# A change to a kernel

A Trainium2 kernel in raw Bass. Each change is traced through the code before it is run; then its result is given, and at the end why.

## The inputs

From the reference program:

~~~python
kernel_name = 'mk_sandwich_d1_jaxref_r4_c14b80'
_drawn_inputs = setup_inputs
def setup_inputs(seed: int=0):
    np.random.seed(seed)
    _w = jnp.asarray
    def _L0_attn_setup():
        import jax, jax.numpy as jnp
        import numpy as np
        D_MODEL = 256
        N_HEADS = 16
        HEAD_DIM = D_MODEL // N_HEADS
        MAX_LEN = 512
        BATCH = 2
        SEQ = 512
        key = jax.random.key(seed)
        ks = jax.random.split(key, 10)
        s = 1.0 / np.sqrt(D_MODEL)
        inp = {'x': jax.random.normal(ks[0], (BATCH, SEQ, D_MODEL), dtype=jnp.float32), 'Wq': jax.random.uniform(ks[1], (D_MODEL, D_MODEL), jnp.float32, -s, s), 'bq': jax.random.uniform(ks[2], (D_MODEL,), jnp.float32, -s, s), 'Wk': jax.random.uniform(ks[3], (D_MODEL, D_MODEL), jnp.float32, -s, s), 'bk': jax.random.uniform(ks[4], (D_MODEL,), jnp.float32, -s, s), 'Wv': jax.random.uniform(ks[5], (D_MODEL, D_MODEL), jnp.float32, -s, s), 'bv': jax.random.uniform(ks[6], (D_MODEL,), jnp.float32, -s, s), 'Wo': jax.random.uniform(ks[7], (D_MODEL, D_MODEL), jnp.float32, -s, s), 'bo': jax.random.uniform(ks[8], (D_MODEL,), jnp.float32, -s, s), 'rel_emb': jax.random.normal(ks[9], (MAX_LEN * 2 - 1, HEAD_DIM), dtype=jnp.float32)}
        return inp
    _L0_attn_in = _L0_attn_setup()
    def _L0_ffn_setup():
        import jax, jax.numpy as jnp
        import numpy as np
        B, S, D = (8, 1024, 256)
        E, R, K = (6, 16, 2)
        key = jax.random.key(seed)
        ks = jax.random.split(key, 9)
        sc = 0.02
        return {'x': jax.random.normal(ks[0], (B, S, D), jnp.float32), 'base_W': jax.random.normal(ks[1], (D, D), jnp.float32) * sc, 'base_b': jax.random.normal(ks[2], (D,), jnp.float32) * sc, 'shared_A': jax.random.normal(ks[3], (R, D), jnp.float32) * sc, 'shared_B': jax.random.normal(ks[4], (D, R), jnp.float32) * sc, 'routed_A': jax.random.normal(ks[5], (E, R, D), jnp.float32) * sc, 'routed_B': jax.random.normal(ks[6], (E, D, R), jnp.float32) * sc, 'router_W': jax.random.normal(ks[7], (E, D), jnp.float32) * sc, 'router_b': jax.random.normal(ks[8], (E,), jnp.float32) * sc}
    _L0_ffn_in = _L0_ffn_setup()
    _d = {'L0_attn_x': _L0_attn_in['x'], 'L0_attn_Wq': _L0_attn_in['Wq'], 'L0_attn_bq': _L0_attn_in['bq'], 'L0_attn_Wk': _L0_attn_in['Wk'], 'L0_attn_bk': _L0_attn_in['bk'], 'L0_attn_Wv': _L0_attn_in['Wv'], 'L0_attn_bv': _L0_attn_in['bv'], 'L0_attn_Wo': _L0_attn_in['Wo'], 'L0_attn_bo': _L0_attn_in['bo'], 'L0_attn_rel_emb': _L0_attn_in['rel_emb'], 'L0_ffn_base_W': _L0_ffn_in['base_W'], 'L0_ffn_base_b': _L0_ffn_in['base_b'], 'L0_ffn_shared_A': _L0_ffn_in['shared_A'], 'L0_ffn_shared_B': _L0_ffn_in['shared_B'], 'L0_ffn_routed_A': _L0_ffn_in['routed_A'], 'L0_ffn_routed_B': _L0_ffn_in['routed_B'], 'L0_ffn_router_W': _L0_ffn_in['router_W'], 'L0_ffn_router_b': _L0_ffn_in['router_b']}
    _x0 = _d['L0_attn_x']
    _d['L0_attn_x'] = jax.random.normal(jax.random.fold_in(jax.random.key(seed), 1), (16, 1024, 256), dtype=_x0.dtype)
    del _x0
    return _d
def setup_inputs(seed=0):
    import zlib
    import numpy as np
    out = dict(_drawn_inputs(seed))
    spreads = {}
    factors = {}
    for name, (base, spread) in spreads.items():
        noise = np.random.default_rng([zlib.crc32(name.encode()), seed]).standard_normal(out[name].shape)
        drawn = base * np.exp(spread * noise) if base else spread * noise
        out[name] = jnp.asarray(drawn.astype(out[name].dtype))
    for name, factor in factors.items():
        out[name] = (out[name] * factor).astype(out[name].dtype)
    return out
~~~

## The kernel

This version passes the check below. Parts that the changes do not touch are left out, as marked.

~~~python
from contextlib import ExitStack
import numpy as np
import concourse.bass as bass
from concourse import mybir
B, L, D = 16, 1024, 256
H, HD = 16, 16
MAX_LEN = 512
NREL = 2 * MAX_LEN - 1
E, R = 6, 16
P = 128
NT = B * L // P
TPB = L // P
JC = L // P
NJP = JC // 2
IW = 32
NI = P // IW
# ... lines 17 to 22 stand in the diff
NU = 2 * L
NA = R + E * R
# ... lines 25 to 31 stand in the diff
                    shAT, shBT, roAT, roBT, rtT, rtb, out):
    f32, f16 = mybir.dt.float32, mybir.dt.float16
    ALU = mybir.AluOpType
    ACT = mybir.ActivationFunctionType
    AX = mybir.AxisListType
    qk_s = nc.dram_tensor("qk_s", (2, 2, B + 1, D, L), f16, kind="Internal").ap()
    v_s = nc.dram_tensor("v_s", ((B + 1) * TPB, P, H * 32), f32, kind="Internal").ap()
    t_s = nc.dram_tensor("t_s", (2, HD, NU + 1), f16, kind="Internal").ap()
    tw_s = nc.dram_tensor("tw_s", (3 * HD, NU), f16, kind="Internal").ap()
    ctx = ExitStack()
    with ctx:
        def sb(name, shape, dt=f32):
            return ctx.enter_context(nc.sbuf_tensor(name, shape, dt))
# ... lines 45 to 53 stand in the diff
        one = sb("one", [P, 1])
        w_q = sb("w_q", [P, 2, D])
        w_k = sb("w_k", [P, 2, D])
# ... lines 57 to 61 left out
        w_q2 = sb("w_q2", [P, 2, 2, D], f16)
        w_k2 = sb("w_k2", [P, 2, 2, D], f16)
        w_v2 = sb("w_v2", [P, 2, 2, D], f16)
        w_o2 = sb("w_o2", [P, 2, 2, D], f16)
        w_base2 = sb("w_base2", [P, 2, 2, D], f16)
        w_a2 = sb("w_a2", [P, 2, 2, NH], f16)
        w_b2 = sb("w_b2", [NA, 2, D], f16)
# ... lines 69 to 73 left out
        relf = sb("relf", [HD, NREL])
        tf = sb("tf", [HD, NU + 1])
        th = sb("th", [HD, NU + 1], f16)
        tl = sb("tl", [HD, NU + 1], f16)
# ... lines 78 to 89 stand in the diff
        nmin = sb("nmin", [P, H])
        dm = sb("dm", [P, NJP, H])
        wst = sb("wst", [P, NJP, H])
        wp = sb("wp", [P, NJP, H, 17])
        osum = sb("osum", [P, H, 17])
        rden = sb("rden", [P, H])
        o = sb("o", [P, H, HD])
        oT = sb("oT", [P, 2, P])
        oT2 = sb("oT2", [P, 2, 2, P], f16)
# ... lines 99 to 101 left out
        xT2 = sb("xT2", [P, 2, 2, P], f16)
# ... lines 103 to 152 left out
        hT2 = sb("hT2", [NA, 2, P], f16)
        osum2 = sb("osum2", [P, 2, H, 17])
        y20 = sb("y20", [P, D])
        y2 = sb("y2", [P, D])
        y2n = sb("y2n", [P, D])
        res = sb("res", [P, D])
# ... lines 159 to 167 stand in the diff
        s_tsplit = sem("s_tsplit")
        s_tst = sem("s_tst")
        s_tws = sem("s_tws")
        s_tw = [sem(f"s_tw{j}") for j in range(NJP)]
# ... lines 172 to 177 stand in the diff
        s_nm = sem("s_nm")
        s_shift = sem("s_shift")
        s_exp = sem("s_exp")
        s_pv = sem("s_pv")
        s_ot = sem("s_ot")
        s_ott = sem("s_ott")
        s_part = sem("s_part")
        s_dm = sem("s_dm")
        s_wst = sem("s_wst")
        s_wp = sem("s_wp")
# ... lines 188 to 193 left out
        s_nmtp = sem("s_nmtp")
        s_nmt = sem("s_nmt")
# ... lines 196 to 223 left out
        s_xT = sem("s_xT")
        s_qkp = sem("s_qkp")
        s_qkf = sem("s_qkf")
# ... lines 227 to 229 left out
        s_vf = sem("s_vf")
        s_v = sem("s_v")
        s_vst = sem("s_vst")
        s_nmr = sem("s_nmr")
# ... lines 234 to 240 left out
        s_y2n = sem("s_y2n")
        s_step = sem("s_step")
        N_CONST = 20 * 16
# ... lines 244 to 260 stand in the diff
            def const(dst, src):
                sp.dma_start(dst, src).then_inc(s_const, 16)
            def two(a):
                return a.rearrange("(c p) n -> p c n", p=P)
            sp.sem_inc(s_out, 16)
            const(relf[:, :], relT)
            for dst, src in ((w_q, wqT), (w_k, wkT), (w_v, wvT), (w_o, woT), (w_base, baseT)):
                const(dst[:, :, :], two(src))
# ... lines 269 to 276 left out
            for dst, src in ((b_v, bv), (b_o, bo), (b_base, base_b), (b_rt, rtb)):
# ... lines 278 to 280 left out
            sp.wait_ge(s_xn, 1)
            sp.dma_start(xin[:, :], x[P:2 * P, :]).then_inc(s_x, 16)
            sp.wait_ge(s_tsplit, 2)
            sp.dma_start(t_s[0], th[:, :]).then_inc(s_tst, 16)
            sp.dma_start(t_s[1], tl[:, :]).then_inc(s_tst, 16)
            sp.wait_ge(s_tst, 32)
            for k, part in enumerate(SPLIT_ST):
                sp.dma_start(tw_s[k * HD:(k + 1) * HD, :], t_s[part, :, 1:1 + NU]).then_inc(s_tws, 16)
            sp.wait_ge(s_tws, 3 * 16)
            def load_window(it, jp):
                u = (TPB - 1) * P - it * P + 2 * P * jp
                for c in range(2):
                    v = u + c * P
                    sp.dma_start(tw[c * HALF:c * HALF + 3 * HD, jp, :],
                                 tw_s[:, bass.ds(v, TWC)] if not isinstance(v, int)
                                 else tw_s[:, v:v + TWC]).then_inc(s_tw[jp], 16)
            def load_raw(b, it):
                for c in range(2):
# ... lines 299 to 305 stand in the diff
                        r = c * HALF + k * HD
                        src = qk_s[part, 1, b].rearrange("(h d) t -> d h t", d=HD)
                        j = (2 * jp + c) * P
                        sp.dma_start(ks[r:r + HD, :, jp, :], src[:, :, j:j + P]).then_inc(s_ks[jp], 16)
            def load_values(b, jp):
                n = b * TPB + 2 * jp
                src = v_s[n:n + 2] if isinstance(n, int) else v_s[bass.ds(n, 2)]
                sp.dma_start(vs[:, 2 * jp:2 * jp + 2, :, :].rearrange("p c h d -> p c (h d)"),
                             src.rearrange("c p f -> p c f")).then_inc(s_vs[jp], 16)
            def after(sem, value):
                sp.wait_ge(sem, value)
                sp.sem_inc(s_step, 1)
            def tile(b, it, att, proj, a, bb, new=False, last=False, end=False, wrap=False, first=False):
                t = b * TPB + it
                n = t + TPB
                if att:
                    if not first:
                        after(s_scores, t * NG)
                        load_window(it, NJP - 1)
# ... lines 325 to 334 stand in the diff
                        load_raw(b, it + 1)
                if a:
                    after(s_x1, t - 1)
                    row = (t - 1) * P
                    sp.dma_start(xr[:, :], x[row:row + P, :] if isinstance(row, int)
                                 else x[bass.ds(row, P), :]).then_inc(s_xr, 16)
                if new:
                    after(s_pv, t * NJP)
                    after(s_vst, n * 16)
                    load_values(b, NJP - 1)
                if att and not end:
                    nit = 0 if last else it + 1
                    after(s_scores, t * NG + NI)
                    load_window(nit, 0)
                    if last:
                        load_keys(b + 1, 0)
                if proj:
                    after(s_xn, n + 2)
                    row = it * P if wrap else (n + 2) * P
                    sp.dma_start(xin[:, :], x[row:row + P, :] if isinstance(row, int)
                                 else x[bass.ds(row, P), :]).then_inc(s_x, 16)
# ... lines 356 to 363 left out
                if proj:
                    after(s_qks, n + 1)
                    for part, src in ((0, qkh), (1, qkl)):
                        for sel in range(2):
                            dst = qk_s[part, sel, b + 1].rearrange("(c p) t -> p c t", p=P)
                            sp.dma_start(dst[:, :, it * P:it * P + P] if isinstance(it, int)
                                         else dst[:, :, bass.ds(it * P, P)],
                                         src[:, 2 * sel:2 * sel + 2, :]).then_inc(s_qkst, 16)
# ... lines 372 to 379 left out
                if proj:
                    after(s_v, n + 1)
                    dst = v_s[n] if isinstance(n, int) else v_s[bass.ds(n, 1)].rearrange("a p f -> (a p) f")
                    sp.dma_start(dst, vpad[:, :, :].rearrange("p h d -> p (h d)")).then_inc(s_vst, 16)
# ... lines 384 to 386 left out
                if bb:
                    after(s_res, t - 1)
                    row = (t - 2) * P
                    sp.dma_start(out[row:row + P, :] if isinstance(row, int)
                                 else out[bass.ds(row, P), :], res[:, :]).then_inc(s_out, 16)
            tile(-1, 0, False, True, False, False)
            with sp.Fori(1, TPB) as it:
                tile(-1, it, False, True, False, False)
            for jp in range(NJP):
                load_window(0, jp)
            sp.wait_ge(s_qkst, TPB * 64)
            load_raw(0, 0)
            load_keys(0, 0)
            sp.wait_ge(s_vst, TPB * 16)
            load_values(0, 0)
            for jp in range(1, NJP):
                load_keys(0, jp)
# ... lines 404 to 415 stand in the diff
                tile(b, TPB - 1, True, True, True, True, last=True, end=end, wrap=wrap or turn)
            with sp.Fori(1, B - 2) as b:
                batch(b)
            batch(B - 2, turn=True)
# ... lines 420 to 422 left out
            sp.wait_ge(s_out, NT * 16 + 16)
            sp.wait_ge(s_x, (NT + TPB + 1) * 16)
            sp.wait_ge(s_qkst, (NT + TPB) * 64)
            sp.wait_ge(s_vst, (NT + TPB) * 16)
        @block.gpsimd
        def _(pool):
# ... lines 429 to 459 stand in the diff
                return g.tensor_tensor(dst[:, :], ve[:, :], mhalf[:, :], ALU.pow)
            def split(two, whole, inc):
                g.tensor_tensor(two[0], whole, ones_like(whole), ALU.mult)
                pool.drain()
                g.tensor_tensor(two[1], whole, two[0], ALU.subtract).then_inc(inc, 1)
            def ones_like(x):
                return one[0:x.shape[0], :].to_broadcast(tuple(x.shape))
# ... lines 467 to 472 stand in the diff
                    g.tensor_copy(x1b[:, :], x1[:, :])
                if proj:
                    pool.wait_ge(s_xT, n + 1)
# ... lines 476 to 478 left out
                if a:
                    pool.wait_ge(s_wst, t)
                    pool.wait_ge(s_part, t * NJP)
                    g.tensor_tensor(wp[:, :, :, :].rearrange("p j h d -> p (j h) d"),
                                    parts[:, :, :, :].rearrange("p j h d -> p (j h) d"),
                                    wst[:, :, :].rearrange("p j (h a) -> p (j h) a", a=1)
                                    .to_broadcast((P, NJP * H, 17)), ALU.mult).then_inc(s_wp, 1)
                    pool.drain()
                    wf = wp[:, :, :, :].rearrange("p j h d -> p (j h d)")
                    o2 = osum2[:, :, :, :].rearrange("p j h d -> p (j h d)")
                    n2 = 2 * H * 17
                    g.tensor_tensor(o2, wf[:, 0:n2], wf[:, n2:2 * n2], ALU.add)
                    pool.drain()
                    g.tensor_tensor(osum[:, :, :].rearrange("p h d -> p (h d)"), o2[:, 0:n2 // 2],
                                    o2[:, n2 // 2:n2], ALU.add).then_inc(s_osum, 1)
                if proj:
                    pool.wait_ge(s_qkf, n + 1)
                    g.tensor_tensor(qkb[:, :, :], qkf[:, :, :],
                                    b_qk[:, :].rearrange("p (e a) -> p e a", a=1).to_broadcast((P, 4, P)), ALU.add)
                    pool.drain()
# ... lines 499 to 503 left out
                if proj:
                    pool.wait_ge(s_vst, n * 16)
                    pool.wait_ge(s_vf, n + 1)
                    g.tensor_tensor(vpad[:, :, 0:HD], vf[:, :].rearrange("p (h d) -> p h d", d=HD),
                                    b_v[:, :].rearrange("p (h d) -> p h d", d=HD), ALU.add).then_inc(s_v, 1)
# ... lines 509 to 522 left out
                    rstd(rs3, mv3, ve3).then_inc(s_rs3, 1)
                if a:
# ... lines 525 to 533 stand in the diff
                    g.tensor_tensor(res[:, :], y2n[:, :], x1b[:, :], ALU.add).then_inc(s_res, 1)
            pool.wait_ge(s_mv0, 1)
# ... lines 536 to 538 left out
        def _(pe):
            mm = nc.tensor.matmul
# ... lines 541 to 572 stand in the diff
                    for c in range(2):
                        for q in range(4):
                            h = 4 * col + q
                            last = mm(pw[32 * q:32 * q + 32, col * P:(col + 1) * P], vs[:, 2 * jp + c, h, :],
                                      prob[:, jp % 2, c, h, :], start=(c == 0), stop=(c == 1))
                return last
            def transpose_parts(stage):
                pe.wait_ge(s_ot, stage + 1)
                for col in range(4):
                    last = nc.tensor.transpose(pw[:, col * P:(col + 1) * P], ot[:, col, :], ident[:, :])
                last.then_inc(s_ott, 1)
            def transpose2(dst, src):
                for c in range(2):
                    last = nc.tensor.transpose(dst[:, c * P:(c + 1) * P], src[:, c * P:(c + 1) * P],
                                               ident[:, :])
                return last
            def product(dst, *pairs):
                steps = [(lhs(i), rhs(j)) for lhs, rhs in pairs for i, j in ((0, 0), (0, 1), (1, 0))]
                for m, (lhs, rhs) in enumerate(steps):
                    last = mm(dst, lhs, rhs, start=(m == 0), stop=(m == len(steps) - 1))
# ... lines 593 to 605 stand in the diff
                if g == 3 and b:
# ... lines 607 to 613 stand in the diff
                if g == 11 and a:
                    pe.wait_ge(s_oT2, t)
                    product(p_t, *both(oT2, w_o2)).then_inc(s_wo, 1)
                    return s_y0, t
                if g == 10 and b:
                    pe.wait_ge(s_hw, t - 1)
                    nc.tensor.transpose(p_n[0:NA, :], hw[:, :], ident[:, :]).then_inc(s_hTp, 1)
                    return s_hT, t - 1
                if g == 12 and b:
                    pe.wait_ge(s_hT2, t - 1)
                    product(p_t, *both(x1T2, w_base2), (lambda i: hT2[:, i, :], lambda j: w_b2[:, j, :]))\
                        .then_inc(s_y2p, 1)
                    return s_y20, t - 1
# ... lines 627 to 648 stand in the diff
                    if jp == 0:
                        pe.wait_ge(s_xn, n + 1)
                        transpose2(pw[:, 0:2 * P], xn).then_inc(s_xTp, 1)
                    elif jp == 1:
                        pe.wait_ge(s_xT2, n + 1)
                        for m, w in enumerate((w_q2, w_k2)):
                            for e in range(2):
                                last = product(pw[:, (2 * m + e) * P:(2 * m + e + 1) * P],
                                               *both(w, xT2, slice(e * P, (e + 1) * P)))
                        last.then_inc(s_qkp, 1)
# ... lines 659 to 693 stand in the diff
            A = nc.scalar.activation
            act.wait_ge(s_const, N_CONST)
            act.wait_ge(s_cdve, 1)
            def copy(dst, src):
                return A(dst, src, ACT.Copy)
            def exp(g, buf, count, free):
                jp, i = divmod(g, NI)
                act.wait_ge(s_shift, count)
                if not (isinstance(free, int) and free <= 0):
                    act.wait_ge(s_pv, free)
                A(prob[:, jp % 2, :, :, i * IW:(i + 1) * IW],
# ... lines 705 to 724 stand in the diff
                        act.wait_ge(s_hp, t - 1)
                        copy(hf[:, :], p_t[:, 0:NH]).then_inc(s_hf, 1)
                    if g == 10 and b:
                        act.wait_ge(s_hTp, t - 1)
                        copy(hT[:, :], p_n[0:NA, :]).then_inc(s_hT, 1)
                    if g == 11 and a:
                        act.wait_ge(s_wo, t)
                        copy(y0[:, :], p_t).then_inc(s_y0, 1)
# ... lines 733 to 768 stand in the diff
        def _(dve):
            v = nc.vector
            def stats(st, mv, src):
                v.bn_stats(st[:, :], src)
                dve.drain()
                return v.bn_aggr(mv[:, :], st[:, :])
            def normal(dst, src, mv, rs):
                return v.tensor_scalar(dst, src, mv[:, 0:1], rs[:, 0:1], ALU.subtract, ALU.mult)
            dve.wait_ge(s_const, N_CONST)
            stats(st0, mv0, xin[:, :]).then_inc(s_mv0, 1)
            v.tensor_scalar(w_k[:, :, :], w_k[:, :, :], HD ** -0.5, None, ALU.mult)
            v.tensor_scalar(b_qk[:, 2:4], b_qk[:, 2:4], HD ** -0.5, None, ALU.mult)
            dve.drain()
# ... lines 782 to 785 left out
            dve.drain()
# ... lines 787 to 794 left out
            v.tensor_copy(tf[:, 1 + MAX_LEN + NREL:NU + 1],
                          relf[:, NREL - 1:NREL].to_broadcast((HD, NU - MAX_LEN - NREL)))
            dve.drain()
            v.tensor_copy(th[:, :], tf[:, :]).then_inc(s_tsplit, 1)
            dve.drain()
            v.tensor_tensor(tl[:, :], tf[:, :], th[:, :], ALU.subtract).then_inc(s_tsplit, 1)
            dve.wait_ge(s_cpool, 1)
# ... lines 802 to 812 stand in the diff
                part = nm[:, jp % 2, i * IW:(i + 1) * IW]
# ... lines 814 to 823 stand in the diff
                    dve.drain()
                    v.tensor_tensor(dm[:, :, :], nmin[:, :].rearrange("p (a h) -> p a h", a=1)
                                    .to_broadcast((P, NJP, H)), nmt[:, :, :], ALU.subtract).then_inc(s_dm, 1)
                if g == 2 and proj:
                    dve.wait_ge(s_x, (n + 1) * 16)
                    stats(st0, mv0, xin[:, :]).then_inc(s_mv0, 1)
                if g == 3 and proj:
# ... lines 831 to 833 left out
                if g == 4 and b:
                    dve.wait_ge(s_hf, t - 1)
                    v.tensor_tensor(lg[:, :], hf[:, NA:NH], b_rt[:, :], ALU.add)
                    dve.drain()
                    v.tensor_reduce(nlm[:, :], lg[:, :], axis=AX.X, op=ALU.max, negate=True).then_inc(s_lg, 1)
                if g == 5 and b:
                    dve.wait_ge(s_eg, t - 1)
                    v.reciprocal(rg[:, :], gsum[:, :])
                    dve.drain()
                    v.tensor_scalar(gate[:, :], eg[:, :], rg[:, 0:1], None, ALU.mult)
                    ge = gate[:, :].rearrange("p (e a) -> p e a", a=1).to_broadcast((P, E, E))
                    gf = gate[:, :].rearrange("p (a f) -> p a f", a=1).to_broadcast((P, E, E))
                    dve.drain()
                    v.tensor_tensor(ceq[:, :, :], gf, ge, ALU.is_equal)
                    v.tensor_tensor(cgt[:, :, :], gf, ge, ALU.is_gt)
                if g == 6 and b:
                    dve.drain()
                    v.tensor_tensor(ceqt[:, :, :], ceq[:, :, :], tri[:, :, :], ALU.mult)
                    dve.drain()
# ... lines 853 to 859 stand in the diff
                    v.tensor_tensor(o[:, :, :], osum[:, :, 0:HD], rden[:, :].rearrange("p (h a) -> p h a", a=1)
                                    .to_broadcast((P, H, HD)), ALU.mult).then_inc(s_o, 1)
                if g == 7 and b:
                    dve.drain()
                    v.scalar_tensor_tensor(out=sw[:, :], in0=rank[:, :], scalar=2.0, in1=gate[:, :],
                                           op0=ALU.is_lt, op1=ALU.mult)
                    v.tensor_copy(hw[:, 0:R], hf[:, 0:R])
                if g == 8 and b:
                    dve.drain()
                    v.tensor_reduce(ssum[:, :], sw[:, :], axis=AX.X, op=ALU.add)
                    dve.drain()
                    v.tensor_scalar(ssume[:, :], ssum[:, :], 1e-6, None, ALU.add)
                if g == 9 and b:
                    dve.drain()
                    v.reciprocal(rss[:, :], ssume[:, :])
                    dve.drain()
                    v.tensor_scalar(swn[:, :], sw[:, :], rss[:, 0:1], None, ALU.mult)
                    dve.drain()
                    v.tensor_tensor(hw[:, R:NA].rearrange("p (e r) -> p e r", r=R),
                                    hf[:, R:NA].rearrange("p (e r) -> p e r", r=R),
                                    swn[:, :].rearrange("p (e a) -> p e a", a=1).to_broadcast((P, E, R)),
                                    ALU.mult).then_inc(s_hw, 1)
# ... lines 882 to 896 left out
                if g == 15 and a:
                    dve.wait_ge(s_rs2, t)
# ... lines 899 to 908 stand in the diff
    import concourse.bacc as bacc
    from concourse.bass_utils import run_bass_kernel_spmd
# ... lines 911 to 935 left out
~~~

## The check

Each version is built for the chip and then run in the instruction-level simulator with its race detector on. The run must end, and the outputs must be finite and agree with the reference within bounds. A version can fail by a data race, a semaphore race, a deadlock, NaN or inf, wrong values, a read of memory that it has not written, or a refusal by the build. The simulator fills memory that was never written with NaN and refuses most reads of bytes that still belong to an earlier tile.

## Change 1, to the kernel above

~~~diff
--- before.py
+++ after.py
@@ -17,6 +17,7 @@
 NG = NJP * NI
 HALF = 64
 ROWS = HALF + 3 * HD
+LAG = 2
 SPLIT = (0, 0, 1)
 SPLIT_ST = (0, 1, 0)
 TWC = 2 * P
@@ -25,7 +26,6 @@
 NH = NA + E
 EPS = 1e-5
 NBUF = 3
-UNROLL = 2 * NBUF
 def buffer(t, g):
     return (t * NG + g) % NBUF
 def sandwich_kernel(nc, x, wqT, bq, wkT, bk, wvT, bv, woT, bo, relT, baseT, base_b,
@@ -45,9 +45,9 @@
         def sem(name):
             return ctx.enter_context(nc.semaphore(name))
         ident = sb("ident", [P, P])
-        ident16 = sb("ident16", [H, H], f16)
-        ones16 = sb("ones16", [P, P], f16)
-        mask_h = sb("mask_h", [HALF + H, H, IW], f16)
+        ident16 = sb("ident16", [P, P], f16)
+        pick = sb("pick", [P, H // 2, P], f16)
+        mask_h = sb("mask_h", [P, 2, IW], f16)
         tri = sb("tri", [P, E, E])
         mhalf = sb("mhalf", [P, 1])
         eps = sb("eps", [P, 1])
@@ -78,12 +78,13 @@
         tw = sb("tw", [ROWS, NJP, TWC], f16)
         ks = sb("ks", [ROWS, H, NJP, P], f16)
         vs = sb("vs", [P, JC, H, 32])
-        raw = sb("raw", [ROWS, 2, H, P], f16)
+        raw = sb("raw", [ROWS, H, P], f16)
+        qc = sb("qc", [ROWS, NI, H, IW], f16)
+        qr = sb("qr", [ROWS, NI, IW, H], f16)
         prob = sb("prob", [P, 2, 2, H, P])
-        r1 = sb("r1", [P, 2 * H])
-        r2 = sb("r2", [P, 2, HALF])
-        nm = sb("nm", [HALF + H, 2, P], f16)
-        nmm = sb("nmm", [P, H, IW], f16)
+        r1 = sb("r1", [P, 2 * H], f16)
+        nm = sb("nm", [P, 2, P], f16)
+        nmm = sb("nmm", [P, 2, IW], f16)
         ot = sb("ot", [P, 4, P])
         parts = sb("parts", [P, NJP, H, 17])
         nmt = sb("nmt", [P, NJP, H])
@@ -159,9 +160,10 @@
         sc = ctx.enter_context(nc.psum_tensor("sc", [P, 6, 512], f32))
         pw = ctx.enter_context(nc.psum_tensor("pw", [P, 512], f32))
         pm = ctx.enter_context(nc.psum_tensor("pm", [P, 512], f32))
-        p_max = pm[0:HALF + H, 0:P]
-        p_n = pm[:, P:2 * P]
+        p_max = pm[:, 0:2 * P]
+        p_n = pm[:, 2 * P:3 * P]
         p_t = pm[:, 2 * P:4 * P]
+        p_nm = pm[:, 4 * P - H:4 * P]
         s_const = sem("s_const")
         s_cpool = sem("s_cpool")
         s_cdve = sem("s_cdve")
@@ -172,6 +174,7 @@
         s_ks = [sem(f"s_ks{j}") for j in range(NJP)]
         s_vs = [sem(f"s_vs{j}") for j in range(NJP)]
         s_raw = sem("s_raw")
+        s_mask = sem("s_mask")
         s_scores = sem("s_scores")
         s_rmax = sem("s_rmax")
         s_maxT = sem("s_maxT")
@@ -244,17 +247,17 @@
         block = ctx.enter_context(nc.Block())
         def batch_of(t):
             return t // TPB
-        assert (NT - 2) % UNROLL == 0
+        assert (NT - 2) % NBUF == 0
         def passes(eng, tile):
             tile(-TPB, 0, att=False, proj=True, a=False, b=False)
             with eng.Fori(1, TPB) as n:
                 tile(n - TPB, n, att=False, proj=True, a=False, b=False)
             tile(0, TPB, att=True, proj=True, a=False, b=False, ph=0)
             tile(1, TPB + 1, att=True, proj=True, a=True, b=False, ph=1)
-            with nc.Fori(2, NT, UNROLL, engines=(eng.engine,), hint_back_edge=True) as t:
-                for k in range(UNROLL):
-                    tile(t + k, t + (k + TPB), att=True, proj=True, a=True, b=True, ph=2 + k)
-            tile(NT, None, att=False, proj=False, a=True, b=True, ph=NT % UNROLL)
+            with nc.Fori(2, NT, NBUF, engines=(eng.engine,), hint_back_edge=True) as t:
+                for k in range(NBUF):
+                    tile(t + k, t + (k + TPB), att=True, proj=True, a=True, b=True, ph=(2 + k) % NBUF)
+            tile(NT, None, att=False, proj=False, a=True, b=True, ph=NT % NBUF)
             tile(NT + 1, None, att=False, proj=False, a=False, b=True)
         @block.sync
         def _(sp):
@@ -299,7 +302,8 @@
                     for k, part in enumerate(SPLIT):
                         r = c * HALF + k * HD
                         src = qk_s[part, 0, b].rearrange("(h d) t -> d h t", d=HD)
-                        sp.dma_start(raw[r:r + HD, it % 2, :, :], src[:, :, it * P:it * P + P]).then_inc(s_raw, 16)
+                        sp.dma_start(raw[r:r + HD, :, :], src[:, :, it * P:it * P + P] if isinstance(it, int)
+                                     else src[:, :, bass.ds(it * P, P)]).then_inc(s_raw, 16)
             def load_keys(b, jp):
                 for c in range(2):
                     for k, part in enumerate(SPLIT_ST):
@@ -325,10 +329,7 @@
                         if new:
                             after(s_qkst, n * 64)
                             load_keys(b, NJP - 1)
-                    if first:
-                        after(s_raw, 96)
-                    else:
-                        after(s_raw, t * 96 + 96)
+                    after(s_mask, t * NI + NI)
                     if last:
                         load_raw(b + 1, 0)
                     else:
@@ -404,12 +405,12 @@
                 load_values(0, jp)
             tile(0, 0, True, True, False, False, first=True)
             tile(0, 1, True, True, True, False)
-            for it in range(2, TPB - 1):
+            with sp.Fori(2, TPB - 1) as it:
                 tile(0, it, True, True, True, True)
             tile(0, TPB - 1, True, True, True, True, last=True)
             def batch(b, wrap=False, turn=False, end=False):
                 tile(b, 0, True, True, True, True, new=True, wrap=wrap)
-                for it in range(1, TPB - 1 - turn):
+                with sp.Fori(1, TPB - 1 - turn) as it:
                     tile(b, it, True, True, True, True, wrap=wrap)
                 if turn:
                     tile(b, TPB - 2, True, True, True, True, wrap=True)
@@ -429,31 +430,39 @@
             g = nc.gpsimd
             g.memset(ident[:, :], 1.0)
             g.memset(ident16[:, :], 1.0)
-            g.memset(ones16[:, :], 0.0)
-            g.memset(mask_h[:, :, :], 0.0)
-            g.memset(r2[:, :, :], 0.0)
+            g.memset(pick[:, :, :], 0.0)
+            g.memset(mask_h[:, :, :], 1.0)
+            g.memset(raw[:, :, :], 0.0)
             g.memset(tri[:, :, :], 1.0)
             g.memset(mhalf[:, :], -0.5)
             g.memset(eps[:, :], EPS)
             g.memset(one[:, :], 1.0)
             g.memset(vpad[:, :, :], 1.0)
-            g.memset(nmm[:, :, :], 0.0)
             pool.drain()
             def keep(v, op, base, pattern, mult):
                 g.affine_select(out=v, in_=v, compare_op=op, fill=0.0, base=base, pattern=pattern,
                                 channel_multiplier=mult)
             keep(ident[:, :], ALU.is_equal, 0, [[-1, P]], 1)
-            keep(ident16[:, :], ALU.is_equal, 0, [[-1, H]], 1)
+            keep(ident16[:, :], ALU.is_equal, 0, [[-1, P]], 1)
+            half_h = H // 2
+            for h0 in (0, half_h, HALF, HALF + half_h):
+                g.affine_select(out=pick[:, :, :], in_=pick[:, :, :], compare_op=ALU.not_equal, fill=1.0,
+                                base=-h0, pattern=[[-1, half_h], [0, P]], channel_multiplier=1)
+                pool.drain()
             for r in (0, HALF):
-                g.memset(ones16[r:r + 32, :], 1.0)
+                m = mask_h[r:r + HALF, :, :]
+                keep(m[:, 0, :], ALU.is_ge, half_h - 1, [[0, IW]], -1)
+                keep(m[:, 1, :], ALU.is_ge, H - 1, [[0, IW]], -1)
                 pool.drain()
-                keep(ones16[r:r + 32, :], ALU.is_ge, H - 1, [[0, P]], -1)
-                pool.drain()
-                g.affine_select(out=mask_h[:, :, :], in_=mask_h[:, :, :], compare_op=ALU.not_equal, fill=1.0,
-                                base=-r, pattern=[[-1, H], [0, IW]], channel_multiplier=1)
+                keep(m[:, 1, :], ALU.is_ge, -half_h, [[0, IW]], 1)
                 pool.drain()
             keep(tri[:, :, :], ALU.is_gt, 0, [[1, E], [-1, E]], 0)
             pool.drain().then_inc(s_cpool, 1)
+            def mask(i):
+                src = raw[:, :, i * IW:(i + 1) * IW]
+                g.tensor_tensor(qc[:, i, :, :], src, one[0:ROWS, :].rearrange("p (a b) -> p a b", a=1)
+                                .to_broadcast((ROWS, H, IW)), ALU.mult)
+                g.tensor_copy(qr[:, i, :, :].rearrange("p i h -> p h i"), src).then_inc(s_mask, 1)
             def rstd(dst, mv, ve):
                 g.tensor_tensor(ve[:, :], mv[:, 1:2], eps[:, :], ALU.add)
                 pool.drain()
@@ -467,6 +476,13 @@
             def flat(x):
                 return x.rearrange("p c i -> p (c i)")
             def tile(t, n, att, proj, a, b, ph=None):
+                if att:
+                    if isinstance(t, int) and t == 0:
+                        pool.wait_ge(s_raw, 96)
+                        for i in range(NI - 1):
+                            mask(i)
+                    pool.wait_ge(s_scores, t * NG)
+                    mask(NI - 1)
                 if b:
                     pool.wait_ge(s_x1T, t - 1)
                     split([flat(x1T2[:, k, :, :]) for k in range(2)], flat(x1T[:, :, :]), s_x1T2)
@@ -525,9 +541,17 @@
                     pool.wait_ge(s_xr, t * 16)
                     pool.wait_ge(s_yn, t)
                     g.tensor_tensor(x1[:, :], yn[:, :], xr[:, :], ALU.add).then_inc(s_x1, 1)
+                if att:
+                    pool.wait_ge(s_raw, t * 96 + 192)
+                    pool.wait_ge(s_scores, t * NG + NG - NI + 1)
+                    mask(0)
                 if a:
                     pool.wait_ge(s_mv2, t)
                     rstd(rs2, mv2, ve2).then_inc(s_rs2, 1)
+                if att:
+                    for i in range(1, NI - 1):
+                        pool.wait_ge(s_scores, t * NG + NG - NI + i + 1)
+                        mask(i)
                 if b:
                     pool.wait_ge(s_y2n, t - 1)
                     pool.wait_ge(s_out, (t - 1) * 16)
@@ -541,32 +565,37 @@
             pe.wait_ge(s_const, N_CONST)
             pe.wait_ge(s_cpool, 1)
             pe.wait_ge(s_cdve, 1)
-            def scores(g, buf, rb):
+            def content(g, buf):
                 jp, i = divmod(g, NI)
                 for h in range(H):
                     for c in range(2):
                         r = slice(c * HALF, c * HALF + 3 * HD)
-                        last = mm(sc[:, 2 * buf + c, h * IW:(h + 1) * IW], ks[r, h, jp, :],
-                                  raw[r, rb, h, i * IW:(i + 1) * IW],
-                                  start=(h == 0), stop=False, skip_group_check=True)
-                for k in range(i * IW, (i + 1) * IW):
+                        mm(sc[:, 2 * buf + c, h * IW:(h + 1) * IW], ks[r, h, jp, :], qc[r, i, h, :],
+                           start=(h == 0), stop=False, skip_group_check=True)
+            def rel(g, buf):
+                jp, i = divmod(g, NI)
+                for k in range(IW):
+                    u = P - 1 - (i * IW + k)
                     for c in range(2):
                         r = slice(c * HALF, c * HALF + 3 * HD)
-                        last = mm(sc[:, 2 * buf + c, :].rearrange("p (h i) -> p h i", i=IW)[:, :, k - i * IW],
-                                  tw[r, jp, P - 1 - k:2 * P - 1 - k], raw[r, rb, :, k],
+                        last = mm(sc[:, 2 * buf + c, :].rearrange("p (h i) -> p h i", i=IW)[:, :, k],
+                                  tw[r, jp, u:u + P], qr[r, i, k, :],
                                   start=False, stop=False, skip_group_check=True)
                 return last
             def transpose_max(g_count):
                 pe.wait_ge(s_rmax, g_count)
-                nc.tensor.transpose(p_max, r2[:, :, :].rearrange("p c h -> p (c h)")[:, 0:HALF + H], ident[:, :])\
-                  .then_inc(s_maxT, 1)
+                for c in range(2):
+                    heads = r1[:, c * H:(c + 1) * H].rearrange("p (a h) -> p a h", a=1).to_broadcast((P, P // H, H))
+                    last = mm(p_max[:, c * P:(c + 1) * P], heads, ident16[:, :], start=True, stop=True)
+                last.then_inc(s_maxT, 1)
             def shift(buf, g_count):
                 pe.wait_ge(s_nm, g_count)
-                for c in range(2):
-                    r = slice(c * HALF, (c + 1) * HALF)
-                    last = mm(sc[:, 2 * buf + c, :], ones16[r, :],
-                              nmm[r, :, :].rearrange("p h i -> p (h i)"),
-                              start=False, stop=True, skip_group_check=True)
+                for h in range(H // 2):
+                    for c in range(2):
+                        r = slice(c * HALF, (c + 1) * HALF)
+                        pairs = sc[:, 2 * buf + c, :].rearrange("p (s h i) -> p s h i", s=2, i=IW)
+                        last = mm(pairs[:, :, h, :], pick[r, h, :], nmm[r, :, :],
+                                  start=False, stop=(h == H // 2 - 1), skip_group_check=True)
                 last.then_inc(s_shift, 1)
             def pv(jp, half):
                 for col in (2 * half, 2 * half + 1):
@@ -593,13 +622,8 @@
                 return last
             def both(lhs, rhs, cols=slice(None)):
                 return [(lambda i, c=c: lhs[:, i, c, cols], lambda j, c=c: rhs[:, j, c, :]) for c in range(2)]
-            def mixed(t, g, att, a, b):
-                jp, k = divmod(g, NI)
-                if k == 1 and (a if jp == 0 else att):
-                    mm(p_n[:, 0:H], nm[0:H, (jp - 1) % 2, :], ident16[:, :], start=True, stop=True)\
-                        .then_inc(s_nmtp, 1)
-                    return s_nmt, t * NJP + jp
-                if g == 0 and b:
+            def mixed(t, g, a, b):
+                if g == 1 and b:
                     pe.wait_ge(s_xn1, t - 1)
                     transpose2(p_t, xn1).then_inc(s_x1Tp, 1)
                     return s_x1T, t - 1
@@ -607,7 +631,7 @@
                     pe.wait_ge(s_x1T2, t - 1)
                     product(p_t[:, 0:NH], *both(x1T2, w_a2)).then_inc(s_hp, 1)
                     return s_hf, t - 1
-                if g == 8 and a:
+                if g == 9 and a:
                     pe.wait_ge(s_o, t)
                     transpose2(p_t, o[:, :, :].rearrange("p h d -> p (h d)")).then_inc(s_oTp, 1)
                     return s_oT, t
@@ -627,22 +651,10 @@
                 return None
             def wide(t, n, g, att, proj, a):
                 jp, k = divmod(g, NI)
-                if k and (a if jp == 0 else att):
-                    pj = (jp - 1) % NJP
-                    if k == 1:
-                        pe.wait_ge(s_exp, t * NG + g - 1)
-                        pe.wait_ge(s_vs[pj], batch_of(t - 1 if jp == 0 else t) * 16 + 16)
-                        if proj and jp < 3:
-                            pe.wait_ge((s_xT, s_qkf, s_vf)[jp], n + 1)
-                        else:
-                            pe.wait_ge(s_part, t * NJP + jp - 1)
-                        pv(pj, 0)
-                    elif k == 2:
-                        pv(pj, 1).then_inc(s_pv, 1)
-                    else:
-                        transpose_parts(t * NJP + jp - 1)
-                if k == 0 and jp < 3 and proj:
-                    if a if jp == 0 else att:
+                if k == 0 and (a if jp < 2 else att):
+                    transpose_parts(t * NJP + jp - 2)
+                if k == 1 and jp < 3 and proj:
+                    if a if jp < 2 else att:
                         pe.wait_ge(s_part, t * NJP + jp - 1)
                     elif jp == 0:
                         pe.wait_ge(s_vf, n)
@@ -659,35 +671,50 @@
                     else:
                         pe.wait_ge(s_qkf, n + 1)
                         product(pw[:, 0:D], *both(xT2, w_v2)).then_inc(s_vp, 1)
+                if k >= 2 and (a if jp == 0 else att):
+                    pj = (jp - 1) % NJP
+                    if k == 2:
+                        pe.wait_ge(s_exp, t * NG + NI * jp)
+                        pe.wait_ge(s_vs[pj], batch_of(t - 1 if jp == 0 else t) * 16 + 16)
+                        if proj and jp < 3:
+                            pe.wait_ge((s_xT, s_qkf, s_vf)[jp], n + 1)
+                        else:
+                            pe.wait_ge(s_part, t * NJP + jp - 1)
+                        pv(pj, 0)
+                    else:
+                        pv(pj, 1).then_inc(s_pv, 1)
             def tile(t, n, att, proj, a, b, ph=None):
                 read = None
                 for g in range(NG):
                     jp, k = divmod(g, NI)
-                    old = a if g == 0 else att
+                    old = a if g < LAG else att
+                    count = t * NG + g - LAG + 1
+                    if read is not None:
+                        pe.wait_ge(*read)
+                    if k == 3 and (a if jp == 0 else att):
+                        pe.wait_ge(s_nmt, t * NJP + jp)
+                    if old:
+                        transpose_max(count)
+                    wide(t, n, g, att, proj, a)
+                    if old:
+                        pe.wait_ge(s_nmr, count)
+                    if k == 2 and (a if jp == 0 else att):
+                        mm(p_nm, nm[:, (jp - 1) % 2, :], ident16[:, 0:H], start=True, stop=True).then_inc(s_nmtp, 1)
+                    read = mixed(t, g, a, b)
                     if att:
                         if k == 0:
                             pe.wait_ge(s_tw[jp], t * 32 + 32)
                             pe.wait_ge(s_ks[jp], batch_of(t) * 96 + 96)
-                        if g == 0:
-                            pe.wait_ge(s_raw, t * 96 + 96)
+                        if jp == 0:
+                            pe.wait_ge(s_mask, t * NI + k + 1)
                         free = t * NG + g - NBUF + 1
                         if not (isinstance(free, int) and free <= 0):
                             pe.wait_ge(s_exp, free)
-                        scores(g, buffer(ph, g), ph % 2).then_inc(s_scores, 1)
-                    if read is not None:
-                        pe.wait_ge(*read)
+                        content(g, buffer(ph, g))
                     if old:
-                        transpose_max(t * NG + g)
-                    wide_first = k == 1 or g in (0, 8)
-                    if wide_first:
-                        wide(t, n, g, att, proj, a)
-                    if old:
-                        pe.wait_ge(s_nmr, t * NG + g)
-                    read = mixed(t, g, att, a, b)
-                    if not wide_first:
-                        wide(t, n, g, att, proj, a)
-                    if old:
-                        shift(buffer(ph, g - 1), t * NG + g)
+                        shift(buffer(ph, g - LAG), count)
+                    if att:
+                        rel(g, buffer(ph, g)).then_inc(s_scores, 1)
             passes(pe, tile)
         @block.scalar
         def _(act):
@@ -705,20 +732,27 @@
                   sc[:, 2 * buf:2 * buf + 2, :].rearrange("p c (h i) -> p c h i", i=IW),
                   ACT.Exp).then_inc(s_exp, 1)
             def before(g, t, ph):
-                pg = (g - 1) % NG
-                exp(pg, buffer(ph, g - 1), t * NG + g, (t - 1 if g == 0 else t) * NJP + pg // NI - 1)
+                pg = (g - LAG) % NG
+                exp(pg, buffer(ph, g - LAG), t * NG + g - LAG + 1,
+                    (t - 1 if g < LAG else t) * NJP + pg // NI - 1)
             def tile(t, n, att, proj, a, b, ph=None):
                 for g in range(NG):
                     jp, k = divmod(g, NI)
                     stage = t * NJP + jp - 1
                     pj = (jp - 1) % NJP
                     old = a if jp == 0 else att
-                    if k == 1 and old:
+                    if k == 2 and old:
                         act.wait_ge(s_nmtp, stage + 1)
                         if jp == 1 and a:
                             act.wait_ge(s_dm, t)
-                        copy(nmt[:, pj, :], p_n[:, 0:H]).then_inc(s_nmt, 1)
-                    if g == 0 and b:
+                        copy(nmt[:, pj, :], p_nm).then_inc(s_nmt, 1)
+                    if k == 0 and (a if jp < 2 else att):
+                        act.wait_ge(s_ott, stage)
+                        if jp == 2 and a:
+                            act.wait_ge(s_wp, t)
+                        copy(parts[:, (jp - 2) % NJP, :, :],
+                             pw[:, :].rearrange("p (h d) -> p h d", d=32)[:, :, 0:17]).then_inc(s_part, 1)
+                    if g == 1 and b:
                         act.wait_ge(s_x1Tp, t - 1)
                         copy(x1T[:, :, :].rearrange("p c i -> p (c i)"), p_t).then_inc(s_x1T, 1)
                     if g == 3 and b:
@@ -733,36 +767,30 @@
                     if g == 12 and b:
                         act.wait_ge(s_y2p, t - 1)
                         copy(y20[:, :], p_t).then_inc(s_y20, 1)
-                    if g == 2 and a:
+                    if g == 4 and a:
                         act.wait_ge(s_dm, t)
                         A(wst[:, :, :], dm[:, :, :], ACT.Exp).then_inc(s_wst, 1)
                     if g == 5 and b:
                         act.wait_ge(s_lg, t - 1)
                         A(eg[:, :], lg[:, :], ACT.Exp, bias=nlm[:, 0:1], accum_out=gsum[:, :]).then_inc(s_eg, 1)
-                    if k == 2 and old:
+                    if k == 3 and old:
                         act.wait_ge(s_pv, stage + 1)
                         copy(ot[:, :, :].rearrange("p c i -> p (c i)"), pw[:, :]).then_inc(s_ot, 1)
-                    if k == 3 and old:
-                        act.wait_ge(s_ott, stage + 1)
-                        if jp == 1 and a:
-                            act.wait_ge(s_wp, t)
-                        copy(parts[:, pj, :, :],
-                             pw[:, :].rearrange("p (h d) -> p h d", d=32)[:, :, 0:17]).then_inc(s_part, 1)
-                    if g == 0 and proj:
+                    if g == 1 and proj:
                         act.wait_ge(s_xTp, n + 1)
                         copy(xT[:, :, :].rearrange("p c i -> p (c i)"), pw[:, 0:2 * P]).then_inc(s_xT, 1)
-                    if g == 4 and proj:
+                    if g == 5 and proj:
                         act.wait_ge(s_qkp, n + 1)
                         act.wait_ge(s_qks, n)
                         copy(qkf[:, :, :].rearrange("p e i -> p (e i)"), pw[:, :]).then_inc(s_qkf, 1)
-                    if g == 8 and proj:
+                    if g == 9 and proj:
                         act.wait_ge(s_vp, n + 1)
                         act.wait_ge(s_v, n)
                         copy(vf[:, :], pw[:, 0:D]).then_inc(s_vf, 1)
-                    if g == 8 and a:
+                    if g == 9 and a:
                         act.wait_ge(s_oTp, t)
                         copy(oT[:, :, :].rearrange("p c i -> p (c i)"), p_t).then_inc(s_oT, 1)
-                    if a if g == 0 else att:
+                    if a if g < LAG else att:
                         before(g, t, ph)
             passes(act, tile)
         @block.vector
@@ -802,11 +830,7 @@
             def maxima(buf, count):
                 dve.wait_ge(s_scores, count)
                 v.tensor_reduce(r1[:, :], sc[:, 2 * buf:2 * buf + 2, :].rearrange("p c (h i) -> p (c h) i", i=IW),
-                                axis=AX.X, op=ALU.max, apply_transpose=True)
-                dve.drain()
-                twice = [r1[:, c * H:(c + 1) * H].rearrange("p (a h) -> p a h", a=1).to_broadcast((P, 2, H))
-                         for c in range(2)]
-                v.tensor_tensor(r2[:, :, 0:H], twice[0], twice[1], ALU.max).then_inc(s_rmax, 1)
+                                axis=AX.X, op=ALU.max, apply_transpose=True).then_inc(s_rmax, 1)
             def spread(g, count):
                 jp, i = divmod(g, NI)
                 dve.wait_ge(s_maxT, count)
@@ -814,10 +838,10 @@
                 v.tensor_reduce(part, p_max.rearrange("h (q i) -> h i q", i=IW), axis=AX.X, op=ALU.max,
                                 negate=True).then_inc(s_nmr, 1)
                 dve.drain()
-                v.tensor_tensor(nmm[0:HALF + H, :, :], part.rearrange("h (a i) -> h a i", a=1)
-                                .to_broadcast((HALF + H, H, IW)), mask_h[:, :, :], ALU.mult).then_inc(s_nm, 1)
+                v.tensor_tensor(nmm[:, :, :], part.rearrange("h (a i) -> h a i", a=1)
+                                .to_broadcast((P, 2, IW)), mask_h[:, :, :], ALU.mult).then_inc(s_nm, 1)
             def side(g, t, n, proj, a, b):
-                if g == 1 and a:
+                if g == 3 and a:
                     dve.wait_ge(s_nmt, t * NJP)
                     v.tensor_reduce(nmin[:, :], nmt[:, :, :].rearrange("p j h -> p h j"), axis=AX.X,
                                     op=ALU.min)
@@ -853,7 +877,7 @@
                     v.tensor_tensor(cadd[:, :, :], cgt[:, :, :], ceqt[:, :, :], ALU.add)
                     dve.drain()
                     v.tensor_reduce(rank[:, :], cadd[:, :, :], axis=AX.X, op=ALU.add)
-                if g == 7 and a:
+                if g == 8 and a:
                     dve.wait_ge(s_osum, t)
                     v.reciprocal(rden[:, :], osum[:, :, 16])
                     dve.drain()
@@ -899,10 +923,10 @@
                     normal(xn1[:, :], x1[:, :], mv2, rs2).then_inc(s_xn1, 1)
             def tile(t, n, att, proj, a, b, ph=None):
                 for g in range(NG):
-                    if a if g == 0 else att:
-                        spread((g - 1) % NG, t * NG + g)
-                    if att:
-                        maxima(buffer(ph, g), t * NG + g + 1)
+                    if a if g < LAG else att:
+                        spread((g - LAG) % NG, t * NG + g - LAG + 1)
+                    if a if g < LAG - 1 else att:
+                        maxima(buffer(ph, g - LAG + 1), t * NG + g - LAG + 2)
                     side(g, t, n, proj, a, b)
             passes(dve, tile)
 def kernel(**inputs):
~~~

### Trace

1. The diff, in order.
- `LAG = 2`; `UNROLL` removed, pass loop steps by `NBUF`, `ph=(2+k) % NBUF`.
- `ident16` is 128x128; `pick` replaces `ones16`; `mask_h` becomes [P,2,IW].
- `raw` single-buffered; new `qc`, `qr`; `r1` f16; `r2` gone; `nm` 128 rows; `nmm` [P,2,IW].
- Bank `pm`: `p_max` columns 0:256, `p_n` 256:384, `p_t` 256:512, `p_nm` 496:512.
- New `s_mask`; sync reloads `raw` after it; two Python loops become `sp.Fori`.
- GpSimd builds constants and runs `mask(i)` in each tile.
- PE: `scores` splits into `content` and `rel`; max, shift, P·V, transposes and `mixed` move.
- ScalarE and VectorE follow the new lag.

2. Buffer phase. `buffer(ph,g)` is (16·ph+g)%3. The loop runs t=2..127, 126 tiles, 42 trips of 3; t=2+3m+k gives t%3=(2+k)%3, equal to `ph`. Tile NT=128 takes ph=2, and 128%3=2. With g-LAG negative, Python's modulo yields (ph+g-2)%3, the buffer of group 14 or 15 of the earlier tile.

3. Does single `raw` get overwritten early? Prologue: `load_raw(0,0)` issues six DMAs, s_raw=96. GpSimd at t=0 waits 96, runs masks 0..2, then `mask(NI - 1)`: s_mask=4. Sync waits `after(s_mask, t * NI + NI)`=4, then loads tile 1. GpSimd waits `t * 96 + 192`=192 before `mask(0)`. Middle t=50: sync waits 204, GpSimd 4992 = 52·96, after 52 loads. Last t=127: sync loads `qk_s[..., b+1]` with b+1=16, inside B+1=17, and GpSimd waits 12384=129·96. Each wait covers every outstanding DMA. The increment sits on the copy, second of two instructions on a strict FIFO per core.

4. Who writes all of `qc`, `qr`? `mask` copies 112 rows, while DMA fills 0..47 and 64..111. Rows 48..63 come from `g.memset(raw[:, :, :], 0.0)`. Sync's first load follows `s_qkst` counts that GpSimd feeds only after that setup. No unwritten row remains.

5. Are `qc`/`qr` reused too soon? `mask(0)` for t+1 waits `t * NG + 13`; the last i=0 use is g=12, whose `rel` raises s_scores to t·16+13. i=1 waits 14, i=2 waits 15, and `mask(3)` waits the next tile's t·NG, group 15. These match.

6. Can that wait chain cycle? At tile t GpSimd blocks on `rel` of g=12. PE at g=12 needs `s_hT2` and group 10's shift. The printed GpSimd order does not put `mask(0)` ahead of anything printed that g=12 needs; the `hT2` split itself is left out. `rs2`, after `mask(0)`, serves VectorE's g=15 side, and masks 1 and 2 need PE only to g=14. PE's first need of the new masks is in tile t+1. No cycle shows.

7. Pipeline counts. VectorE at tile 0: g=0 nothing, g=1 `maxima` of group 0, count 1; g=2 `spread` group 0, count 1, and `maxima` group 1, count 2. PE at g=2 runs `transpose_max(1)`, waits s_nmr 1, then `shift` with s_nm 1. ScalarE at g=2 runs exp of group 0 on s_shift 1. PE content at g=3 waits s_exp 1, the exp of group 0, whose buffer it reuses. At tile 128, g=0 and 1 drain groups 14 and 15. `r1` is rewritten for count c+1 only after `s_maxT` c, and `nmm` for c+1 only after maxT c+1, issued behind shift c on PE, where matmuls complete in order.

8. Is the shift algebra right? `heads` repeats 16 heads over 128 columns, so `p_max` row m carries head m%16 and its 256 columns hold both key chunks. `pick[p,h]` is one at p=h, h+8, 64+h, 72+h. `mask_h` keeps rows 0..7 of each half in slot 0 and 8..15 in slot 1. `pairs[:, :, h, :]` therefore gets heads h and h+8, all 16 over eight steps. c=0 and c=1 use separate row halves and separate banks, as these two row tiles, with no wait between them, need.

9. Bank `pw`. k=0 `transpose_parts` waits s_ot; ScalarE copies `parts` at k=0; projections at k=1 wait s_part t·4+jp-1; `pv` at k=2 waits s_xT, s_qkf or s_vf, else that same s_part; k=3 finishes, ScalarE copies `ot`, and the next k=0 waits for it. At t=2, jp=1: s_part 8 covers stages up to 7, the transposes done at g=4. Each PE write waits for the prior reader.

10. Bank `pm`. Each `mixed` result is protected by `pe.wait_ge(*read)` at the next g, and VectorE's read of `p_max` by `pe.wait_ge(s_nmr, count)` ahead of `mixed`. Formerly the `nm` product returned `s_nmt` as its `read`, and no other pm product shared its group. Now at k=2 PE issues `mm(p_nm, nm[:, (jp - 1) % 2, :], ident16[:, 0:H], ...).then_inc(s_nmtp, 1)` and at once `read = mixed(t, g, a, b)`. The reader's wait, `pe.wait_ge(s_nmt, t * NJP + jp)`, comes only at k==3.

11. Which k=2 groups have a `mixed` product? The printed branches are g=1, 3, 9, 10, 11, 12. g=2, 6, 14 have none. g=10 is jp=2, k=2: with b it runs `nc.tensor.transpose(p_n[0:NA, :], hw[:, :], ident[:, :])`. Its guard is only `pe.wait_ge(s_hw, t - 1)`.

12. Does that guard order ScalarE's read? Take t=2. PE's p_nm product raises s_nmtp to 2·4+2=10 (stage 9). ScalarE at g=10 waits 10 and runs `copy(nmt[:, pj, :], p_nm)`, raising s_nmt. s_hw ≥ 1 comes from VectorE's g=9 side, whose printed waits do not include this nmt. VectorE's only printed s_nmt wait is at g=3, t·NJP=8. So PE may write `p_n` during the `p_nm` copy. The guard is already met: PE passed s_nmr 2·16+9, raised in VectorE's g=10 spread, after its g=9 side. The transpose follows the product directly.

13. Do disjoint columns save it? `p_n` is 256:384 and `p_nm` 496:512, so no byte overlaps, but both lie in the one 2 KiB bank of `pm`, and partitions 0..111 touch all four quadrants. The Trainium skill's PSUM page says a TensorE write and a ScalarE read of one bank and quadrant collide even at disjoint columns; the hardware neither arbitrates nor stalls. ScalarE's own order closes nothing: its `hTp` copy comes after `nmt`, but PE does not wait for it before writing. This is unordered from tile 2 through 128's att tiles, each with a and b true.

14. Remaining places. g=1, 3, 9, 11, 12 use `p_t`, overlapping `p_nm`; g=3 and 11 follow the k==3 wait, the others follow an earlier one. `parts[0]` is rewritten at jp=2 after `s_wp` t. `dm` waits s_nmt t·4, raised at ScalarE g=2, and `wst` at g=4. SBUF growth is a few KiB, the total is not printed.

15. Weighing. Counts, buffer reuse and algebra close on printed lines. The one open place is g=10: ScalarE's read of `p_nm` against PE's write of `p_n` in the same bank, with no semaphore between them. It is first possible at t=2 and recurs in each steady tile. Whether it is reported rests on the checker treating a bank as the unit of conflict; the forecast is a PSUM bank race, with a pass as the alternative.

Verdict before the run: it fails with a data race (chance of passing: 35 in 100).

### Result

The version was refused by the build.

~~~text
AssertionError: matmul: the stationary operand (lhsT) lowers to [[32, 128], [0, 8], [1, 16]], which must be a [K, M] pattern with exactly one free dimension (got 3 dims including the partition dim); slice or rearrange lhsT so its free dims merge (the compiler back end: "RHS AP can only have one free dimension")
  line 718, in _: passes(pe, tile)
  line 255, in passes: tile(0, TPB, att=True, proj=True, a=False, b=False, ph=0)
  line 697, in tile: transpose_max(count)
  line 589, in transpose_max: last = mm(p_max[:, c * P:(c + 1) * P], heads, ident16[:, :], start=True, stop=True)
~~~

## Trying a fix

The build says that the stationary operand in `transpose_max` lowers to [[32, 128], [0, 8], [1, 16]]: 128 partitions at the 32-column pitch of `r1`, then two free dimensions, where one is allowed. The change made `heads` by repeating 16 columns 8 times; steps 0 and 1 cannot merge. A repair must give one unit-step range and finite values in all 128 rows of `p_max`, with heads in rows 0..15 and 64..79, the only rows that `mask_h` and `pick` keep. Widening `r1` to HALF + H = 80 zeroed columns lets columns c*H to c*H+63 serve each half in turn. This place keeps the change's single reduce on VectorE; a copied repetition would add an instruction there. The other printed stationary operands have one free dimension.

~~~diff
--- before.py
+++ after.py
@@ -83,5 +83,5 @@
         qr = sb("qr", [ROWS, NI, IW, H], f16)
         prob = sb("prob", [P, 2, 2, H, P])
-        r1 = sb("r1", [P, 2 * H], f16)
+        r1 = sb("r1", [P, HALF + H], f16)
         nm = sb("nm", [P, 2, P], f16)
         nmm = sb("nmm", [P, 2, IW], f16)
@@ -434,4 +434,5 @@
             g.memset(mask_h[:, :, :], 1.0)
             g.memset(raw[:, :, :], 0.0)
+            g.memset(r1[:, :], 0.0)
             g.memset(tri[:, :, :], 1.0)
             g.memset(mhalf[:, :], -0.5)
@@ -586,6 +587,7 @@
                 pe.wait_ge(s_rmax, g_count)
                 for c in range(2):
-                    heads = r1[:, c * H:(c + 1) * H].rearrange("p (a h) -> p a h", a=1).to_broadcast((P, P // H, H))
-                    last = mm(p_max[:, c * P:(c + 1) * P], heads, ident16[:, :], start=True, stop=True)
+                    heads = r1[:, c * H:c * H + HALF]
+                    for r in (0, HALF):
+                        last = mm(p_max[r:r + HALF, c * P:(c + 1) * P], heads, ident16[:, :], start=True, stop=True)
                 last.then_inc(s_maxT, 1)
             def shift(buf, g_count):
@@ -830,5 +832,5 @@
             def maxima(buf, count):
                 dve.wait_ge(s_scores, count)
-                v.tensor_reduce(r1[:, :], sc[:, 2 * buf:2 * buf + 2, :].rearrange("p c (h i) -> p (c h) i", i=IW),
+                v.tensor_reduce(r1[:, 0:2 * H], sc[:, 2 * buf:2 * buf + 2, :].rearrange("p c (h i) -> p (c h) i", i=IW),
                                 axis=AX.X, op=ALU.max, apply_transpose=True).then_inc(s_rmax, 1)
             def spread(g, count):
~~~

Each stationary operand is now 64 contiguous columns, and four products fill all of `p_max`; surplus rows hold finite values that the mask zeroes. GpSimd's memset precedes `s_cpool`, which VectorE and PE await. `r1` grows by 96 bytes per partition. Faults hidden by the refusal remain possible: the f16 output of the transposing reduce, and the unordered accesses to bank `pm` at g=10 in steps 10 to 13. These weigh against a pass about evenly. Chance of passing: 48 in 100.

The patched version failed with a data race.

~~~text
PsumBankConflict: PSUM bank conflict (core 0): Activation READ(pm) and the earlier PE WRITE(pm) both use PSUM bank 7, partitions 0-31, and nothing orders them: the earlier instruction is PE instruction #5557 and engine Activation is only synchronized with PE instructions through #5556. Two engines may not access one 2048-byte PSUM bank within the same 32-partition quadrant at the same time, reads included and whether or not their bytes overlap (here partitions 0-111 on PE and 0-127 on Activation): the bank is one single-ported RAM per partition and the hardware does not arbitrate. On trn2 the NEFF runs to completion and NRT reports TRAINIUM_NC_ERROR_TYPE_PSUM_COLLISION (NRT_EXEC_COMPLETED_WITH_ERR, code 1004), a colliding read can return corrupted data and a colliding Activation or DVE write is mostly dropped; measured for every pairing of a PE write, an Activation read or write and a DVE read or write in one block, clean across quadrants and across banks. Order the two with a semaphore wait, or put them on different banks. (neuron-cc's scheduler fences such pairs, in a pass concours
~~~

### A second try, on top of the first

The first fault is gone: the build accepts the operand, and the bank fault that the refusal hid now shows. It is the one of steps 10 to 13. Activation's read is likely the `nmt` copy from `p_nm`; PE #5557, likely the transpose into `p_n` at g=10 (its 112 partitions match 0-111), directly follows #5556, likely the `p_nm` product, up to which alone Activation is synchronized. Both columns lie in bank 7. The change lets `mixed` follow that product at k=2 and waits for `s_nmt` only at k==3. A repair must hold the transpose until `s_nmt` reaches t * NJP + 2. The wait belongs beside the product: in `mixed`, whose arguments lack `att`, it would also run at tiles NT and NT+1, whose g=10 never raises that count. Among the printed k=2 groups only g=10 has a `mixed` product.

~~~diff
--- before.py
+++ after.py
@@ -703,4 +703,6 @@
                     if k == 2 and (a if jp == 0 else att):
                         mm(p_nm, nm[:, (jp - 1) % 2, :], ident16[:, 0:H], start=True, stop=True).then_inc(s_nmtp, 1)
+                        if g == 10 and b:
+                            pe.wait_ge(s_nmt, t * NJP + jp)
                     read = mixed(t, g, a, b)
                     if att:
~~~

`s_nmt` is raised by the copy that reads `p_nm`, so the transpose now starts after that read. At t=2 the wait is for 10. ScalarE needs only the product and earlier PE work to get there: its exp before g=10 takes the shift of PE's g=9, so no cycle arises. The other printed products in `pm` already wait for the prior reader. What remains is a fault later in the run or wrong values, which makes a pass likely but not sure. Chance of passing: 73 in 100.

The patched version passed the check.

The last run confirms the wait at g=10 together with the first try's lines; it was not run on a chip. The patch cures the fault. It gives up the overlap of the `nmt` copy with PE's g=10 transpose and `content`. Moving the k==3 wait directly after the product would also do. Four phrases are false. "A repair must give one unit-step range": the build asks for one free dimension, not for a unit step. "A repair must give" finite values "in all 128 rows": `spread` could read fewer rows. "A repair must hold the transpose": the transpose could also be issued before the product. "ScalarE needs only the product and earlier PE work": its `s_wp` wait at g=8 needs GpSimd.

## Why change 1 failed

Two rules decide the case. By the build's message, a stationary operand needs exactly one free dimension. By the Trainium skill's PSUM page, two engines may not access one bank and quadrant at once, even at disjoint columns. Before the change, the transposed maxima went through `r2`, whose columns formed one run, and the `nm` product stood inside `mixed`, so its `s_nmt` wait came before the next product in `pm`.

On a chip. The build refuses this version, so no program exists and nothing reaches a chip.

The trace in hindsight. Step 8 is where the refusal was missed. It read `heads` only for its values ("repeats 16 heads over 128 columns") and took a broadcast view as a legal stationary operand; no step wrote out its pattern. Step 15 carried the omission on: g=10 was not "the one open place", because the legality of `heads` was open too, and the forecast weighed only a data race against a pass.

The fault found in steps 10 to 12 and the bank rule in step 13 hold, and the first try's run bore them out once the build accepted the operand. Step 13's range has a slip: the last tile with the fault is 127, since tile 128 has `att=False` and issues no `p_nm` product at jp=2. The patched version closes the place with a wait for `s_nmt` beside that product. Step 10 says that formerly "no other pm product shared its group"; the old `transpose_max` did, ahead of its own `s_nmr` wait, and only the other products of `mixed` did not. Step 14 has a slip that changes nothing: g=3 writes only `p_t[:, 0:NH]`, 118 columns (256..373), which do not overlap `p_nm`.

To carry over. When a change gives a matmul a new broadcast or rearranged stationary operand, write out its [step, count] pairs and check that the free dimensions merge into one; a repeated (step 0) axis in front of a run of steps does not. When it moves a PSUM product away from the wait for its reader, check every write to that bank that shares a quadrant with the read and is issued before that wait, whatever its columns.
